# A change to a kernel

A Trainium2 kernel in raw Bass. Each change is traced through the code before it is run; then its result is given, and at the end why.

## The kernel

This version passes the check below. Parts that the changes do not touch are left out, as marked.

~~~python
from contextlib import ExitStack
import concourse.bass as bass
from concourse import mybir
F32, F16, BF16, I32 = mybir.dt.float32, mybir.dt.float16, mybir.dt.bfloat16, mybir.dt.int32
ALU = mybir.AluOpType
ACT = mybir.ActivationFunctionType
AX = mybir.AxisListType
P = 128
B, T, D, E = 16, 512, 512, 1024
NT, NC, NE = T // P, D // P, E // P
HEADS = (16, 8)
EPS = 1e-5
XS = 2048.0
PS = 16384.0
ROOT = 22.63
MASKED = -3.0e38
WK, WQ, WV, WO = range(4)
HI, LO = 0, 1
G, LNB, FS, FB, BK, BE = 0, 4, 8, 12, 16, 20
NV = 28
PRODUCTS = ((HI, HI), (HI, LO), (LO, HI))
PROJ, TR, TAIL = 0, 3, 5
def build(nc, x, cond, mask0, mask1, w, vec, out):
    with ExitStack() as ctx:
        def sb(name, shape, dt):
            return ctx.enter_context(nc.sbuf_tensor(name, shape, dt))
        def sem(name):
            return ctx.enter_context(nc.semaphore(name))
        wsp = [sb(f"wsp{L}", [P, 4, 2, NC, D], F16) for L in range(2)]
        xin = [sb(f"xin{L}", [P, NT, D], F32) for L in range(2)]
        xr = [sb(f"xr{L}", [P, NT, D], F32) for L in range(2)]
        xh = sb("xh", [P, NT, D], F32)
        yh = sb("yh", [P, NT, D], F32)
        xT = sb("xT", [P, 2, NC, T], F16)
        kf = sb("kf", [P, NC, T], F32)
        qf = sb("qf", [P, NT, D], F32)
        Ks = sb("Ks", [P, 2, NT, D], F16)
        Vs = sb("Vs", [P, 2, NT, D], F16)
        qT = sb("qT", [P, 2, NC, T], F16)
        hT = sb("hT", [P, 2, NC, T], F16)
        af = sb("af", [P, D], F32)
        As = sb("As", [P, 2, D], F16)
        vtmp = sb("vtmp", [P, 2, D], F32)
        z = sb("z", [P, 2, T], F32)
        th = sb("th", [P, 2, T], F32)
        madd = sb("madd", [P, T], F32)
        bc = [sb(f"bc{L}", [P, 3, D], F32) for L in range(2)]
        diag = [sb(f"diag{L}", [P, D], BF16) for L in range(2)]
        ident = sb("ident", [P, P], F32)
        rows = sb("rows", [2 * NV, P], F32)
        cols = sb("cols", [P, 2 * NV], F32)
        embT = sb("embT", [P, NE, B], F32)
        tab = [sb(f"tab{L}", [P, B, 12], F32) for L in range(2)]
        film_t = sb("film_t", [P, 2, NC, B], F32)
        vms = sb("vms", [P, NT], F32)
        ghs = sb("ghs", [P, 8], F32)
        sc = [sb(f"sc{L}", [P, 40], F32) for L in range(2)]
        gs = sb("gs", [P, 4, NC], F32)
        gabs = sb("gabs", [P, NC], F32)
        kam = sb("kam", [P, 2, NC], F32)
        bkp = sb("bkp", [P, 2, NC], F32)
        kbias = sb("kbias", [P, NC], F32)
        nan0 = sb("nan0", [P, 2], F32)
        nkmax = sb("nkmax", [P, NC], F32)
        ksum = sb("ksum", [P, NC], F32)
# ... lines 66 to 79 left out
        ps = ctx.enter_context(nc.psum_tensor("ps", [P, 8, 512], F32))
        AM, AR, S, INV = 0, 6, 12, 18
        CK, CQ, CV, CO, EPSY = 24, 25, 26, 27, 28
        TMP = 30
        FILM, VAL = 4, 5
        def raw(m):
            return wsp[1][:, m].rearrange("p a k n -> p (a k n)").bitcast(F32).rearrange("p (k n) -> p k n", k=NC)
        stage = (xr[1][:, :, :], xin[1][:, :, :])
        def wraw(L, m):
            return raw(m) if L == 0 else stage[m % 2]
        def quarter(i):
            return stage[i % 2].rearrange("p t n -> p (t n)").rearrange("p (k n) -> p k n", k=NE)
        s_x, s_rows, s_bc, s_small, s_mask, s_zero = sem("s_x"), sem("s_rows"), sem("s_bc"), sem("s_small"), sem("s_mask"), sem("s_zero")
        s_w0 = [sem(f"s_w0_{m}") for m in range(4)]
        s_stage = [sem("s_stageA"), sem("s_stageB")]
# ... lines 95 to 101 left out
        act_xhi, act_kf, act_ke, act_khi, act_qe, act_qhi, act_vhi = (sem(f"act_{n}") for n in ("xhi", "kf", "ke", "khi", "qe", "qhi", "vhi"))
        act_ahi, act_yh, act_z, act_th, act_hhi = (sem(f"act_{n}") for n in ("ahi", "yh", "z", "th", "hhi"))
        dve_xst, dve_xag, dve_xvar, dve_xh, dve_xlo = (sem(f"dve_{n}") for n in ("xst", "xag", "xvar", "xh", "xlo"))
        dve_kmax, dve_ksum, dve_klo, dve_kb, dve_kb1 = (sem(f"dve_{n}") for n in ("kmax", "ksum", "klo", "kb", "kb1"))
        dve_q, dve_qmax, dve_qs, dve_rq, dve_qlo = (sem(f"dve_{n}") for n in ("q", "qmax", "qs", "rq", "qlo"))
        dve_v, dve_vlo, dve_af, dve_alo = (sem(f"dve_{n}") for n in ("v", "vlo", "af", "alo"))
        dve_yst, dve_yag, dve_yvar, dve_ynb = (sem(f"dve_{n}") for n in ("yst", "yag", "yvar", "ynb"))
        dve_h, dve_o = sem("dve_h"), sem("dve_o")
        pool_vm, pool_gh, pool_km, pool_kn, pool_qs, pool_qn, pool_xr, pool_xstd, pool_ystd, pool_madd, pool_hlo = (
            sem(f"pool_{n}") for n in ("vm", "gh", "km", "kn", "qs", "qn", "xr", "xstd", "ystd", "madd", "hlo"))
        def c1(L, j):
            return sc[L][:, j:j + 1]
        def heads(ap, L):
            return ap.rearrange("p (h e) -> p h e", h=HEADS[L])
        def per_head(ap, L):
            return ap[:, 0:HEADS[L]].rearrange("p (h e) -> p h e", e=1).to_broadcast((P, HEADS[L], D // HEADS[L]))
        x_rows = x.rearrange("b (t p) d -> b p t d", p=P)
        out_rows = out.rearrange("b (t p) d -> b p t d", p=P)
        def reused(u, n):
            return not (isinstance(u, int) and u < n)
        def count(eng, n):
            return n if isinstance(n, int) else eng.snap(eng.to_reg(n))
        block = ctx.enter_context(nc.Block())
        @block.sync
        def _(sp):
            for t in range(NT):
                sp.sem_inc(s_store[t], 16)
            sp.dma_start(xin[0][:, :, :], x_rows[0]).then_inc(s_x, 16)
            for L in range(2):
                r = NV * L
                for name, n in (("g", 4), ("lnb", 4), ("fs", 4), ("fb", 4), ("bk", 4), ("be", 8)):
                    sp.dma_start(rows[r:r + n, :], vec[L][name].rearrange("(r p) -> r p", p=P)).then_inc(s_rows, 16)
                    r += n
            for m in range(4):
                sp.dma_start(raw(m), w[0][m].rearrange("(k p) n -> p k n", p=P)).then_inc(s_w0[m], 16)
                if m == 0:
                    sp.dma_start(vtmp[0:B, 0, :].bitcast(I32), mask0).then_inc(s_small, 16)
                    sp.dma_start(vtmp[0:B, 1, :], mask1).then_inc(s_small, 16)
                    sp.dma_start(z[0:B, :, :].rearrange("p a n -> p (a n)"), cond).then_inc(s_small, 16)
                    sp.dma_start(madd[:, :].bitcast(I32), mask0[0:1, :].to_broadcast((P, T))).then_inc(s_mask, 16)
                    for L in range(2):
                        for j, name in enumerate(("bq", "bv", "bo")):
                            sp.dma_start(bc[L][:, j, :], vec[L][name].rearrange("(a n) -> a n", a=1).to_broadcast((P, D))).then_inc(s_bc, 16)
            def load_mask(u, L, b, tests):
                n0 = count(sp, 4 * u)
                n1 = count(sp, tests)
                sp.wait_ge(s_rows, 16 * 12)
                sp.wait_ge(pool_km, n0)
                sp.wait_ge(dve_kb, n1)
                if L == 1:
                    sp.dma_start(madd[:, :], mask1[bass.ds(b, 1), :].to_broadcast((P, T))).then_inc(s_mask, 16)
                else:
                    sp.dma_start(madd[:, :].bitcast(I32), mask0[bass.ds(b, 1), :].to_broadcast((P, T))).then_inc(s_mask, 16)
            def load_x(b, before):
                n0 = count(sp, 4 * before + 4)
                n1 = count(sp, 4 * before + 4)
                sp.wait_ge(s_rows, 16 * 12)
                sp.wait_ge(dve_xh, n0)
                sp.wait_ge(pool_xr, n1)
                sp.dma_start(xin[0][:, :, :], x_rows[b]).then_inc(s_x, 16)
            def load_stage(j):
# ... lines 163 to 172 left out
                if 4 <= j < 8:
                    sp.dma_start(stage[j % 2], w[1][j - 4].rearrange("(k p) n -> p k n", p=P)).then_inc(s_stage[j % 2], 16)
                else:
                    L, q = (0, j) if j < 4 else (1, j - 8)
                    sp.dma_start(quarter(j), w[L][4].rearrange("(k p) n -> p k n", p=P)[:, :, 256 * q:256 * q + 256]).then_inc(s_stage[j % 2], 16)
            load_stage(0)
# ... lines 179 to 184 left out
            def store(b, u):
                for t in range(NT):
                    n = count(sp, 4 * u + t + 1)
                    sp.wait_ge(s_rows, 16 * 12)
                    sp.wait_ge(dve_o, n)
                    sp.dma_start(out_rows[b][:, t, :], xr[1][:, t, :]).then_inc(s_store[t], 16)
# ... lines 191 to 201 left out
        def _(pool):
            def tt(o, a, b, op):
                return nc.gpsimd.tensor_tensor(o, a, b, op)
            pool.memset(ident[:, :], 0.0).then_inc(pool_const, 1)
# ... lines 206 to 222 left out
            def bounds(L, js):
                for j in js:
                    pool.wait_ge(dve_am, 5 * L + j + 1)
                    pool.partition_all_reduce(c1(L, AR + j), c1(L, AM + j), P, bass.bass_isa.ReduceOp.max).then_inc(pool_am, 1)
            def mask_add(u, L):
                n = count(pool, 16 * (u + 1))
                pool.wait_ge(pool_const, 4)
                pool.wait_ge(s_mask, n)
                if L == 0:
                    pool.tensor_scalar(madd[:, :], madd[:, :].bitcast(I32), 1.0, MASKED, ALU.is_equal, ALU.mult).then_inc(pool_madd, 1)
                else:
                    pool.tensor_scalar(madd[:, :], madd[:, :], 1.0, 1.0e6, ALU.subtract, ALU.mult).then_inc(pool_madd, 1)
            def x_std(u):
                pool.wait_ge(dve_xvar, u + 1)
                tt(xr_std[:, :], xvar[:, :], mhalf[:, :], ALU.pow).then_inc(pool_xstd, 1)
            def prepare(u, L, b):
                x_std(u)
                mask_add(u, L)
            def residual(u, L, b, t):
                if L == 1:
                    pool.wait_ge(s_store[t], 16 * (b + 1))
                tt(xr[L][:, t, :], xin[L][:, t, :], bc[L][:, 2, :], ALU.add).then_inc(pool_xr, 1)
            def step(u, A, Bu, N, between=None):
                late = Bu is not None and A is not None and A[0] == Bu[0]
                u_is_0 = Bu is None
                v = u - 1
                def key_mask(c):
                    pool.wait_ge(act_kf, 4 * u + c + 1)
                    if c == 0:
                        pool.wait_ge(pool_madd, u + 1)
                    tt(kf[:, c, :], kf[:, c, :], madd[:, :], ALU.add).then_inc(pool_km, 1)
                def key_norm(c):
                    if c == 0:
                        n = count(pool, u + 1)
                        pool.wait_ge(pool_const, 4)
                        pool.wait_ge(dve_ksum, n)
                    pool.tensor_scalar(kf[:, c, :], kf[:, c, :], rk[:, c:c + 1], PS, ALU.mult, ALU.mult).then_inc(pool_kn, 1)
                def query_shift(t):
                    pool.wait_ge(dve_qmax, 4 * u + t + 1)
                    tt(heads(qf[:, t, :], A[0]), heads(qf[:, t, :], A[0]), per_head(nqmax[:, t], A[0]), ALU.add).then_inc(pool_qs, 1)
                def query_norm(t):
                    pool.wait_ge(dve_rq, 4 * u + t + 1)
                    pool.wait_ge(act_qe, 4 * u + t + 1)
                    tt(heads(qf[:, t, :], A[0]), heads(qf[:, t, :], A[0]), per_head(rq[:, t], A[0]), ALU.mult).then_inc(pool_qn, 1)
                def h_lo(c):
                    pool.wait_ge(act_hhi, 4 * v + c + 1)
                    tt(hT[:, LO, c, :], z[:, c % 2, :], hT[:, HI, c, :], ALU.subtract).then_inc(pool_hlo, 1)
                def y_std(t):
                    pool.wait_ge(dve_yvar, 4 * v + t + 1)
                    tt(yr_std[:, t:t + 1], yvar[:, t:t + 1], mhalf[:, 0:1], ALU.pow).then_inc(pool_ystd, 1)
                if A:
                    if u_is_0:
                        pool.wait_ge(dve_prep, 1)
                        pool.wait_ge(s_bc, 16 * 6)
                    else:
                        pool.wait_ge(dve_prep, A[0] + 1)
                        pool.wait_ge(act_vhi, 4 * u)
                        pool.wait_ge(dve_vlo, 4 * u)
                    pool.tensor_copy(vms[:, :], tab[A[0]][:, bass.ds(A[1], 1), 0:4].rearrange("p a c -> p (a c)")).then_inc(pool_vm, 1)
                if Bu:
                    pool.wait_ge(dve_film, Bu[0] + 1)
                    if reused(u, 2):
                        pool.wait_ge(act_z, 4 * v)
                    pool.tensor_copy(ghs[:, :], tab[Bu[0]][:, bass.ds(Bu[1], 1), 4:12].rearrange("p a c -> p (a c)")).then_inc(pool_gh, 1)
                if A:
                    if A[0] == 0:
                        pool.wait_ge(s_x, 16 * (A[1] + 1))
                    if reused(u, 2) and not late:
                        pool.wait_ge(dve_o, 4 * v)
                    key_mask(0)
# ... lines 293 to 359 left out
        def _(act):
            def split_weights(L, ms):
                for m in ms:
                    act.wait_ge(dve_scale, 4 * L + m + 1)
                    if L == 1:
                        act.wait_ge(pe_bias, 3)
                        act.wait_ge(dve_wlo, 4)
                    for k in range(NC):
                        last = nc.scalar.activation(wsp[L][:, m, HI, k, :], wraw(L, m)[:, k, :], ACT.Copy, scale=gs[:, m, k:k + 1])
                    last.then_inc(act_whi, 1)
            def prepare(u):
                for j in range(NC):
                    act.wait_ge(pe_xt, 4 * u + j + 1)
                    if j == 0 and reused(u, 1):
                        act.wait_ge(pe_v, 4 * u)
                    nc.scalar.activation(xT[:, HI, j, :], ps[:, TR + j % 2, :], ACT.Copy).then_inc(act_xhi, 1)
            def step(u, A, Bu, N, between=None):
                v = u - 1
                def keys(c):
                    act.wait_ge(pe_k, 4 * u + c + 1)
                    if c == 0:
                        act.wait_ge(dve_prep, A[0] + 1)
                        if A[0] == 0:
                            act.wait_ge(dve_kb, A[1] + 1)
                        if Bu:
                            act.wait_ge(pe_kt, 4 * u)
                    bias = kbias if A[0] == 0 else bkp[:, 1]
                    nc.scalar.activation(kf[:, c, :], ps[:, PROJ + c % 3, :], ACT.Identity, bias=bias[:, c:c + 1],
                                         scale=c1(A[0], CK)).then_inc(act_kf, 1)
                def key_exp(c):
                    act.wait_ge(dve_kmax, 4 * u + c + 1)
                    nc.scalar.activation(kf[:, c, :], kf[:, c, :], ACT.Exp, bias=nkmax[:, c:c + 1],
                                         accum_out=ksum[:, c:c + 1]).then_inc(act_ke, 1)
                def y_norm(t):
                    act.wait_ge(dve_ynb, 4 * v + t + 1)
                    if t == 0 and reused(u, 2):
                        act.wait_ge(pe_yt, 4 * v)
                    nc.scalar.activation(yh[:, t, :], ps[:, TAIL + (1 + t) % 3, :], ACT.Identity, bias=ynb[:, t:t + 1],
                                         scale=yr_std[:, t:t + 1]).then_inc(act_yh, 1)
                def query_exp(t):
                    act.wait_ge(pool_qs, 4 * u + t + 1)
                    nc.scalar.activation(qf[:, t, :], qf[:, t, :], ACT.Exp).then_inc(act_qe, 1)
                def film_in(c):
                    act.wait_ge(pe_yt, 4 * v + c + 1)
                    if c == 0:
                        act.wait_ge(pool_gh, v + 1)
                    if c >= 2 or reused(u, 2):
                        act.wait_ge(pool_hlo, 4 * v + c - 1)
                    nc.scalar.activation(z[:, c % 2, :], ps[:, TR + c % 2, :], ACT.Identity, bias=ghs[:, 4 + c:5 + c],
                                         scale=ghs[:, c:c + 1]).then_inc(act_z, 1)
                def tanh(c):
                    act.wait_ge(act_z, 4 * v + c + 1)
                    if c >= 2 or reused(u, 2):
                        act.wait_ge(dve_h, 4 * v + c - 1)
                    nc.scalar.activation(th[:, c % 2, :], z[:, c % 2, :], ACT.Tanh, scale=c1(Bu[0], INV + FILM)).then_inc(act_th, 1)
                def h_hi(c):
                    act.wait_ge(dve_h, 4 * v + c + 1)
                    if c == 0 and reused(u, 2):
                        act.wait_ge(pe_o, 4 * v)
                    nc.scalar.activation(hT[:, HI, c, :], z[:, c % 2, :], ACT.Copy).then_inc(act_hhi, 1)
                def k_hi(t):
                    act.wait_ge(pe_kt, 4 * u + t + 1)
                    nc.scalar.activation(Ks[:, HI, t, :], ps[:, TR + t % 2, :], ACT.Copy).then_inc(act_khi, 1)
                def v_hi(t):
                    act.wait_ge(dve_v, 4 * u + t + 1)
                    if t == 0:
                        act.wait_ge(pool_vm, u + 1)
                        if Bu:
                            act.wait_ge(pe_at, u)
                    nc.scalar.activation(Vs[:, HI, t, :], vtmp[:, t % 2, :], ACT.Copy, scale=vms[:, t:t + 1]).then_inc(act_vhi, 1)
                def q_hi(c):
                    act.wait_ge(pe_qt, 4 * u + c + 1)
                    if c == 0 and Bu:
                        act.wait_ge(pe_y, 4 * u)
                    nc.scalar.activation(qT[:, HI, c, :], ps[:, TR + c % 2, :], ACT.Copy, scale=PS).then_inc(act_qhi, 1)
                if A:
                    keys(0)
                if Bu:
                    act.wait_ge(dve_af, v + 1)
                    if reused(u, 2):
                        act.wait_ge(pe_y, 4 * v)
                    nc.scalar.activation(As[:, HI, :], af[:, :], ACT.Copy).then_inc(act_ahi, 1)
                if A:
                    key_exp(0)
# ... lines 444 to 449 left out
                    key_exp(2)
                    keys(3)
                if Bu:
                    y_norm(1)
                    y_norm(2)
                if A:
                    key_exp(3)
                    query_exp(0)
                if Bu:
                    y_norm(3)
                if A:
                    query_exp(1)
                    query_exp(2)
                if Bu:
                    film_in(0)
                    film_in(1)
                    tanh(0)
                    tanh(1)
                if A:
                    query_exp(3)
                if Bu:
                    h_hi(0)
                    h_hi(1)
                    film_in(2)
                    film_in(3)
                    tanh(2)
                    tanh(3)
                if A:
                    v_hi(0)
                if Bu:
                    h_hi(2)
                    h_hi(3)
                if A:
                    k_hi(0)
                    k_hi(1)
                    v_hi(1)
                    k_hi(2)
                    k_hi(3)
                    v_hi(2)
                    q_hi(0)
                    q_hi(1)
                    v_hi(3)
                    if between:
                        between()
                    q_hi(2)
                    q_hi(3)
                    if N:
                        prepare(u + 1)
            act.wait_ge(dve_pro, 2)
            nc.scalar.activation(th[0:B, :, :].rearrange("p a n -> p (a n)"), z[0:B, :, :].rearrange("p a n -> p (a n)"),
                                 ACT.Tanh).then_inc(act_pro, 1)
            prepare(0)
            split_weights(0, (WK, WQ, WV))
            step(0, (0, 0), None, None)
            split_weights(0, (WO,))
            prepare(1)
            step(1, (0, 1), (0, 0), None, between=lambda: split_weights(1, (WK, WQ, WV, WO)))
            prepare(2)
            with act.Fori(1, B - 1) as i:
                step(2 * i, (1, i - 1), (0, i), (0, i + 1))
                step(2 * i + 1, (0, i + 1), (1, i - 1), (1, i))
            step(30, (1, 14), (0, 15), None)
            prepare(31)
            step(31, (1, 15), (1, 14), None)
            step(32, None, (1, 15), None)
        @block.vector
        def _(dve):
            ts, stt, tt = nc.vector.tensor_scalar, nc.vector.scalar_tensor_tensor, nc.vector.tensor_tensor
            steps = [0]
            def link(ins):
                steps[0] += 1
                ins.then_inc(dve_pro, 1)
                dve.wait_ge(dve_pro, steps[0])
            def power(L, src, j):
                bits = c1(L, TMP).bitcast(I32)
                link(ts(c1(L, TMP), src, 2.0 ** -20, None, ALU.max))
                link(ts(bits, bits, 0x7F800000, None, ALU.bitwise_and))
                link(ts(c1(L, S + j).bitcast(I32), bits, -1.0, float(268 << 23), ALU.mult, ALU.add))
                link(ts(c1(L, INV + j).bitcast(I32), bits, float(14 << 23), None, ALU.subtract))
            def split_weights(L, ms):
                g = cols[:, NV * L + G:NV * L + G + NC]
                for m in ms:
                    if L == 0:
                        dve.wait_ge(s_w0[m], 16)
                    else:
                        dve.wait_ge(s_stage[m % 2], 16 * (3 + m // 2))
                    link(nc.vector.tensor_reduce(kam[:, 0, :], wraw(L, m), AX.X, ALU.max, apply_absolute_value=True))
                    if m != WO:
                        link(tt(kam[:, 0, :], kam[:, 0, :], gabs[:, :], ALU.mult))
                    nc.vector.reduce_max(c1(L, AM + m), kam[:, 0, :], AX.X).then_inc(dve_am, 1)
                    dve.wait_ge(pool_am, 5 * L + m + 1)
                    power(L, c1(L, AR + m), m)
                    if m != WO:
                        ins = ts(gs[:, m, :], g, c1(L, S + m), None, ALU.mult)
                    else:
                        ins = ts(gs[:, m, :], ident[:, 0:NC], 0.0, c1(L, S + m), ALU.mult, ALU.add)
                    ins.then_inc(dve_scale, 1)
                    dve.wait_ge(dve_scale, 4 * L + m + 1)
                    dve.wait_ge(act_whi, 4 * L + m + 1)
                    for k in range(NC):
                        ins = stt(wsp[L][:, m, LO, k, :], wraw(L, m)[:, k, :], gs[:, m, k:k + 1], wsp[L][:, m, HI, k, :],
                                  ALU.mult, ALU.subtract)
                    ins.then_inc(dve_wlo, 1)
                    if m == WK:
                        dve.wait_ge(pe_bias, 3 * L + 1)
                        link(tt(bkp[:, L, :], ps[:, TAIL, 0:NC], cols[:, NV * L + BK:NV * L + BK + NC], ALU.add))
                        link(ts(c1(L, CK), c1(L, INV + WK), 1.0 / XS, None, ALU.mult))
                    elif m == WQ:
                        dve.wait_ge(pe_bias, 3 * L + 2)
                        dve.wait_ge(s_bc, 16 * 6)
                        link(tt(bc[L][:, 0, :], ps[:, TAIL + 1, :], bc[L][:, 0, :], ALU.add))
                        link(ts(c1(L, CQ), c1(L, INV + WQ), 1.0 / XS, None, ALU.mult))
                    elif m == WV:
                        dve.wait_ge(pe_bias, 3 * L + 3)
                        link(tt(bc[L][:, 1, :], ps[:, TAIL + 2, :], bc[L][:, 1, :], ALU.add))
                        link(ts(c1(L, CV), c1(L, INV + WV), 1.0 / XS, None, ALU.mult))
                        link(nc.vector.tensor_reduce(c1(L, TMP + 1), bc[L][:, 1, :], AX.X, ALU.max, apply_absolute_value=True))
                        link(stt(c1(L, TMP + 1), c1(L, AR + WV), float(D), c1(L, TMP + 1), ALU.mult, ALU.add))
                        power(L, c1(L, TMP + 1), VAL)
                        link(ts(c1(L, TMP + 2), c1(L, S + VAL), PS, None, ALU.mult))
                        link(tt(c1(L, TMP + 2), c1(L, TMP + 2), c1(L, TMP + 2), ALU.mult))
                        link(ts(c1(L, EPSY), c1(L, TMP + 2), EPS, None, ALU.mult))
                        link(ts(tab[L][:, :, 0:NT], tab[L][:, :, 0:NT], c1(L, S + VAL), None, ALU.mult))
                        nc.vector.tensor_copy(c1(L, TMP + 3), c1(L, EPSY)).then_inc(dve_prep, 1)
            def film(L):
# ... lines 575 to 577 left out
                for c in range(NC):
                    nc.vector.tensor_scalar(film_t[:, 0, c, :], f[:, c, :], cols[:, c0 + BE + c:c0 + BE + c + 1], 1.0, ALU.add, ALU.add)
                    ins = ts(film_t[:, 1, c, :], f[:, NC + c, :], cols[:, c0 + BE + NC + c:c0 + BE + NC + c + 1], None, ALU.add)
                link(ins)
                for c in range(NC):
                    ts(tab[L][:, :, 4 + c], film_t[:, 0, c, :], cols[:, c0 + FS + c:c0 + FS + c + 1], 0.5, ALU.mult, ALU.mult)
                    ins = stt(film_t[:, 1, c, :], film_t[:, 0, c, :], cols[:, c0 + FB + c:c0 + FB + c + 1], film_t[:, 1, c, :], ALU.mult, ALU.add)
                link(ins)
                for c in range(NC):
# ... lines 587 to 589 left out
                gain, shift = tab[L][:, :, 4:8], tab[L][:, :, 8:12]
                link(stt(a, gain, -1.0, gain, ALU.mult, ALU.max))
                link(stt(b, shift, -1.0, shift, ALU.mult, ALU.max))
                link(ts(film_t[:, 1, :, :], film_t[:, 1, :, :], 2.0, None, ALU.mult))
                link(stt(film_t[:, 0, :, :], film_t[:, 0, :, :], 2.0 * ROOT, film_t[:, 1, :, :], ALU.mult, ALU.add))
                nc.vector.reduce_max(c1(L, AM + FILM), film_t[:, 0, :, :].rearrange("p c b -> p (c b)"), AX.X).then_inc(dve_am, 1)
                dve.wait_ge(pool_am, 5 * L + 5)
                power(L, c1(L, AR + FILM), FILM)
                link(ts(tab[L][:, :, 4:12], tab[L][:, :, 4:12], c1(L, S + FILM), None, ALU.mult))
                tt(c1(L, CO), c1(L, INV + WO), c1(L, INV + FILM), ALU.mult).then_inc(dve_film, 1)
                dve.wait_ge(dve_film, L + 1)
            def x_stats(u, L, b, t, tails):
                if t == 0:
                    if L == 0:
                        dve.wait_ge(s_x, 16 * (b + 1))
                    else:
                        dve.wait_ge(dve_o, 4 * tails)
                nc.vector.bn_stats(xbs[:, t, :], xin[L][:, t, :]).then_inc(dve_xst, 1)
            def x_mean(u):
                for t in range(NT):
                    nc.vector.bn_aggr(xmv[:, t, :], xbs[:, t, :]).then_inc(dve_xag, 1)
                dve.wait_ge(dve_xag, 4 * u + 4)
                ts(xvar[:, :], xmv[:, :, 1], EPS, XS ** -2, ALU.add, ALU.mult).then_inc(dve_xvar, 1)
            def x_norm(u, L, t):
                if t == 0:
                    dve.wait_ge(pool_xstd, u + 1)
                    if reused(u, 1):
                        dve.wait_ge(pe_xt, 4 * u)
                ts(xh[:, t, :], xin[L][:, t, :], xmv[:, t, 0:1], xr_std[:, t:t + 1], ALU.subtract, ALU.mult).then_inc(dve_xh, 1)
            def x_lo(u, j):
                dve.wait_ge(act_xhi, 4 * u + j + 1)
                stt(xT[:, LO, j, :], ps[:, TR + j % 2, :], 1.0, xT[:, HI, j, :], ALU.mult, ALU.subtract).then_inc(dve_xlo, 1)
            def all_masked(u, b):
                dve.wait_ge(pool_madd, u + 1)
                nc.vector.reduce_max(nan0[:, 0:1], madd[:, :], AX.X).then_inc(dve_kb1, 1)
                dve.wait_ge(dve_kb1, 2 * b + 1)
                ts(nan0[:, 1:2], nan0[:, 0:1], 10.0, 0.0, ALU.mult, ALU.mult).then_inc(dve_kb1, 1)
                dve.wait_ge(dve_kb1, 2 * b + 2)
                ts(kbias[:, :], bkp[:, 0, :], nan0[:, 1:2], None, ALU.add).then_inc(dve_kb, 1)
            def step(u, A, Bu, N, between=None):
                v = u - 1
                def key_max(c, stats=False):
                    dve.wait_ge(pool_km, 4 * u + c + 1)
                    if stats:
                        dve.wait_ge(dve_xst, 4 * u + 8)
                    nc.vector.reduce_max(nkmax[:, c:c + 1], kf[:, c, :], AX.X, negate=True).then_inc(dve_kmax, 1)
                def y_stats(t):
                    dve.wait_ge(pe_y, 4 * v + t + 1)
                    nc.vector.bn_stats(ybs[:, t, :], ps[:, TAIL + (1 + t) % 3, :]).then_inc(dve_yst, 1)
                    n = count(dve, 4 * v + t + 1)
                    dve.wait_ge(s_rows, 16 * 12)
                    dve.wait_ge(dve_yst, n)
                    nc.vector.bn_aggr(ymv[:, t, :], ybs[:, t, :]).then_inc(dve_yag, 1)
                    dve.wait_ge(dve_yag, 4 * v + t + 1)
                    ts(yvar[:, t:t + 1], ymv[:, t, 1:2], c1(Bu[0], EPSY), None, ALU.add).then_inc(dve_yvar, 1)
                def y_shift(t):
                    dve.wait_ge(pool_ystd, 4 * v + t + 1)
                    stt(ynb[:, t:t + 1], ymv[:, t, 0:1], -1.0, yr_std[:, t:t + 1], ALU.mult, ALU.mult).then_inc(dve_ynb, 1)
                def query(t):
                    dve.wait_ge(pe_q, 4 * u + t + 1)
                    if t == 0 and Bu:
                        dve.wait_ge(pe_qt, 4 * u)
                    stt(qf[:, t, :], ps[:, PROJ + (4 + t) % 3, :], c1(A[0], CQ), bc[A[0]][:, 0, :], ALU.mult, ALU.add).then_inc(dve_q, 1)
                    dve.wait_ge(dve_q, 4 * u + t + 1)
                    nc.vector.reduce_max(nqmax[:, t, 0:HEADS[A[0]]], heads(qf[:, t, :], A[0]), AX.X, negate=True).then_inc(dve_qmax, 1)
                def query_sum(t):
                    dve.wait_ge(act_qe, 4 * u + t + 1)
                    h = HEADS[A[0]]
                    nc.vector.reduce_sum(qsum[:, t, 0:h], heads(qf[:, t, :], A[0]), AX.X).then_inc(dve_qs, 1)
                    dve.wait_ge(dve_qs, 4 * u + t + 1)
                    nc.vector.reciprocal(rq[:, t, 0:h], qsum[:, t, 0:h]).then_inc(dve_rq, 1)
                def silu(c):
                    dve.wait_ge(act_th, 4 * v + c + 1)
                    stt(z[:, c % 2, :], th[:, c % 2, :], 1.0, z[:, c % 2, :], ALU.add, ALU.mult).then_inc(dve_h, 1)
                def value(t):
                    dve.wait_ge(pe_v, 4 * u + t + 1)
                    if t >= 2 or Bu:
                        dve.wait_ge(dve_vlo, 4 * u + t - 1)
                    stt(vtmp[:, t % 2, :], ps[:, PROJ + (8 + t) % 3, :], c1(A[0], CV), bc[A[0]][:, 1, :], ALU.mult, ALU.add).then_inc(dve_v, 1)
                def v_lo(t):
                    dve.wait_ge(act_vhi, 4 * u + t + 1)
                    stt(Vs[:, LO, t, :], vtmp[:, t % 2, :], vms[:, t:t + 1], Vs[:, HI, t, :], ALU.mult, ALU.subtract).then_inc(dve_vlo, 1)
                def k_lo(t):
                    dve.wait_ge(act_khi, 4 * u + t + 1)
                    stt(Ks[:, LO, t, :], ps[:, TR + t % 2, :], 1.0, Ks[:, HI, t, :], ALU.mult, ALU.subtract).then_inc(dve_klo, 1)
                def q_lo(c):
                    dve.wait_ge(act_qhi, 4 * u + c + 1)
                    stt(qT[:, LO, c, :], ps[:, TR + c % 2, :], PS, qT[:, HI, c, :], ALU.mult, ALU.subtract).then_inc(dve_qlo, 1)
                def output(t):
                    dve.wait_ge(pe_o, 4 * v + t + 1)
                    L, b = Bu
                    if t == 0:
                        dve.wait_ge(pool_xr, 4 * u + 4 if L == 0 and A and A[0] == 1 else 4 * v + 4)
                        if L == 0 and isinstance(u, int) and u == 1:
                            dve.wait_ge(pe_film, 8)
                    dst = xin[1] if L == 0 else xr[1]
                    stt(dst[:, t, :], ps[:, TAIL + (5 + t) % 3, :], c1(L, CO), xr[L][:, t, :], ALU.mult, ALU.add).then_inc(dve_o, 1)
                if A:
                    key_max(0)
                if Bu:
                    dve.wait_ge(pe_at, v + 1)
                    if reused(u, 2):
                        dve.wait_ge(dve_alo, v)
                    stt(af[:, :], ps[:, TAIL, :], 1.0 / PS, diag[Bu[0]][:, :], ALU.mult, ALU.mult).then_inc(dve_af, 1)
                    dve.wait_ge(act_ahi, v + 1)
                    tt(As[:, LO, :], af[:, :], As[:, HI, :], ALU.subtract).then_inc(dve_alo, 1)
                if N:
                    x_stats(u + 1, *N, 0, v)
# ... lines 698 to 776 left out
                    x_lo(u + 1, 1)
                if Bu:
                    output(2)
                if N:
                    if N[0] == 0:
                        all_masked(u + 1, N[1])
                    x_lo(u + 1, 2)
                    x_lo(u + 1, 3)
                if Bu:
                    output(3)
            def prepare(u, L, b):
                for t in range(NT):
                    x_stats(u, L, b, t, u - 1)
                dve.wait_ge(dve_xst, 4 * u + 4)
                x_mean(u)
                for t in range(NT):
                    x_norm(u, L, t)
                for j in range(NC):
                    x_lo(u, j)
            dve.wait_ge(s_small, 48)
            link(ts(vtmp[0:B, 0, :], vtmp[0:B, 0, :].bitcast(I32), 1.0, -1.0, ALU.is_equal, ALU.mult))
            zc, tc = z[0:B, :, :].rearrange("p a n -> p (a n)"), th[0:B, :, :].rearrange("p a n -> p (a n)")
            link(ts(zc, zc, 0.5, None, ALU.mult))
            link(ts(vtmp[0:B, 0, :], vtmp[0:B, 0, :], 1.0, None, ALU.add))
            dve.wait_ge(act_pro, 1)
            link(stt(zc, tc, 1.0, zc, ALU.add, ALU.mult))
            dve.wait_ge(pe_pro, 1)
            link(nc.vector.tensor_copy(cols[:, :], ps[:, TR, 0:2 * NV]))
            dve.wait_ge(pe_pro, 2)
            link(nc.vector.tensor_copy(embT[:, :, :], ps[:, TR + 1, 0:NE * B].rearrange("p (k b) -> p k b", k=NE)))
            for L in range(2):
                c = (NE + NT * L) * B
                link(nc.vector.tensor_copy(tab[L][:, :, 0:NT], ps[:, TR + 1, c:c + NT * B].rearrange("p (t b) -> p b t", t=NT)))
            def norm_vectors(L):
                g, b = (cols[:, NV * L + j:NV * L + j + NC] for j in (G, LNB))
                link(stt(gabs[:, :], g, -1.0, g, ALU.mult, ALU.max))
                link(nc.vector.tensor_copy(af[:, :].rearrange("p (k n) -> p k n", k=NC),
                                           b.rearrange("p (k n) -> p k n", n=1).to_broadcast((P, NC, P))))
                nc.vector.tensor_copy(c1(L, TMP + 4), gabs[:, 0:1]).then_inc(dve_bias, 1)
            def second_layer():
                norm_vectors(1)
                split_weights(1, (WK, WQ, WV, WO))
                film(1)
# ... lines 820 to 838 left out
        def _(pe):
            mm = nc.tensor.matmul
            def prepare(u):
                for j in range(NC):
                    x_transpose(u, j)
            def x_transpose(u, j):
                if j == 0:
                    pe.wait_ge(dve_xh, 4 * u + 4)
                if j >= 2:
                    pe.wait_ge(dve_xlo, 4 * u + j - 1)
                elif reused(u, 1):
                    pe.wait_ge(dve_qlo, 4 * u - 1 + j)
                for t in range(NT):
                    last = nc.tensor.transpose(ps[:, TR + j % 2, P * t:P * t + P], xh[:, t, P * j:P * j + P], ident[:, :])
                last.then_inc(pe_xt, 1)
            def bias(L):
                for m in (WK, WQ, WV):
                    if L == 0:
                        pe.wait_ge(s_w0[m], 16)
                    else:
                        pe.wait_ge(s_stage[m % 2], 16 * (3 + m // 2))
                    pe.wait_ge(dve_bias, L + 1)
                    W = wraw(L, m)
                    if m == WK:
                        for c in range(NC):
                            for k in range(NC):
                                last = mm(ps[:, TAIL, c:c + 1], W[:, k, P * c:P * c + P], af[:, P * k:P * k + 1],
                                          start=(k == 0), stop=(k == NC - 1))
                    else:
                        for k in range(NC):
                            last = mm(ps[:, TAIL + m, :], af[:, P * k:P * k + P], W[:, k, :], start=(k == 0), stop=(k == NC - 1))
                    last.then_inc(pe_bias, 1)
            def film(L):
                pe.wait_ge(dve_prep, L + 1)
                for q in range(4):
                    j = q + 8 * L
                    pe.wait_ge(s_stage[j % 2], 16 * (j // 2 + 1))
                    for c in (2 * q, 2 * q + 1):
                        for k in range(NE):
                            last = mm(ps[:, TAIL, B * c:B * c + B], quarter(j)[:, k, P * (c % 2):P * (c % 2) + P], embT[:, k, :],
                                      start=(k == 0), stop=(k == NE - 1))
                    last.then_inc(pe_film, 1)
            def step(u, A, Bu, N, between=None):
                v = u - 1
                def product(bank, stationary, moving):
                    n = 0
                    for a, b in PRODUCTS:
                        for k in range(NC):
                            last = mm(ps[:, bank, :], stationary(a, k), moving(b, k), start=(n == 0), stop=(n == 11))
                            n += 1
                    return last
                def keys(c):
                    if c == 0:
                        pe.wait_ge(dve_xlo, 4 * u + 4)
                        pe.wait_ge(dve_wlo, 4 * A[0] + 1)
                    if c < 3:
                        if Bu:
                            pe.wait_ge(dve_v, 4 * u - 2 + c)
                    else:
                        pe.wait_ge(act_kf, 4 * u + 1)
                    W = wsp[A[0]][:, WK]
                    product(PROJ + c % 3, lambda a, k: W[:, a, k, P * c:P * c + P], lambda b, k: xT[:, b, k, :]).then_inc(pe_k, 1)
                def queries(t):
                    if t < 3:
                        pe.wait_ge(act_kf, 4 * u + t + 2)
                    else:
                        pe.wait_ge(dve_q, 4 * u + 1)
                    if t == 0:
                        pe.wait_ge(dve_wlo, 4 * A[0] + 2)
                    W = wsp[A[0]][:, WQ]
                    product(PROJ + (4 + t) % 3, lambda a, k: xT[:, a, k, P * t:P * t + P], lambda b, k: W[:, b, k, :]).then_inc(pe_q, 1)
                def values(t):
                    if t < 3:
                        pe.wait_ge(dve_q, 4 * u + t + 2)
                    else:
                        pe.wait_ge(dve_v, 4 * u + 1)
                    if t == 0:
                        pe.wait_ge(dve_wlo, 4 * A[0] + 3)
                    W = wsp[A[0]][:, WV]
                    product(PROJ + (8 + t) % 3, lambda a, k: xT[:, a, k, P * t:P * t + P], lambda b, k: W[:, b, k, :]).then_inc(pe_v, 1)
                def attention():
                    pe.wait_ge(dve_vlo, 4 * v + 4)
                    pe.wait_ge(dve_klo, 4 * v + 4)
                    if reused(u, 2):
                        pe.wait_ge(dve_o, 4 * v - 2)
                    st, mv = (Vs, Ks) if Bu[0] == 0 else (Ks, Vs)
                    for c in range(NC):
                        n = 0
# ... lines 927 to 932 left out
                def ys(t):
# ... lines 934 to 936 left out
                    if t < 2:
                        if reused(u, 2):
                            pe.wait_ge(dve_o, 4 * v - 1 + t)
                    elif t == 3:
# ... lines 941 to 946 left out
                def y_transpose(c):
                    if c == 0:
                        pe.wait_ge(act_yh, 4 * v + 4)
                    if c < 2:
                        if not A:
                            pe.wait_ge(dve_qlo, 4 * v + 3 + c)
                    else:
                        pe.wait_ge(act_z, 4 * v + c - 1)
                    for t in range(NT):
                        last = nc.tensor.transpose(ps[:, TR + c % 2, P * t:P * t + P], yh[:, t, P * c:P * c + P], ident[:, :])
                    last.then_inc(pe_yt, 1)
                def k_transpose(t):
                    if t == 0:
                        pe.wait_ge(pool_kn, 4 * u + 4)
                    if t >= 2:
                        pe.wait_ge(dve_klo, 4 * u + t - 1)
                    elif Bu:
                        pe.wait_ge(act_z, 4 * v + 3 + t)
                    for c in range(NC):
                        last = nc.tensor.transpose(ps[:, TR + t % 2, P * c:P * c + P], kf[:, c, P * t:P * t + P], ident[:, :])
                    last.then_inc(pe_kt, 1)
                def q_transpose(c):
                    if c == 0:
                        pe.wait_ge(pool_qn, 4 * u + 4)
                    if c >= 2:
                        pe.wait_ge(dve_qlo, 4 * u + c - 1)
                    else:
                        pe.wait_ge(dve_klo, 4 * u + 3 + c)
                    for t in range(NT):
                        last = nc.tensor.transpose(ps[:, TR + c % 2, P * t:P * t + P], qf[:, t, P * c:P * c + P], ident[:, :])
                    last.then_inc(pe_qt, 1)
                def output(t):
                    if t == 0:
                        pe.wait_ge(pool_hlo, 4 * v + 4)
                        pe.wait_ge(dve_wlo, 4 * Bu[0] + 4)
                    if t < 3:
                        pe.wait_ge(act_yh, 4 * v + t + 2)
                    else:
                        pe.wait_ge(dve_o, 4 * v + 1)
                    W = wsp[Bu[0]][:, WO]
                    product(TAIL + (5 + t) % 3, lambda a, k: hT[:, a, k, P * t:P * t + P], lambda b, k: W[:, b, k, :]).then_inc(pe_o, 1)
                if A:
                    keys(0)
# ... lines 990 to 1049 left out
            pe.wait_ge(s_rows, 16 * 12)
            nc.tensor.transpose(ps[:, TR, 0:2 * NV], rows[:, :], ident[0:2 * NV, 0:2 * NV]).then_inc(pe_pro, 1)
            pe.wait_ge(dve_pro, 4)
            for k in range(NE):
# ... lines 1054 to 1066 left out
            def second_layer():
                pe.wait_ge(act_yh, 4)
                bias(1)
                film(1)
                pe.wait_ge(dve_film, 2)
# ... lines 1072 to 1080 left out
_W = [[f"L0_cond_{n}" for n in ("Wk", "Wq", "Wv", "film_out_W", "film_emb_W")],
      [f"L1_cond_{n}" for n in ("Wk", "Wq", "Wv", "W_out", "W_emb")]]
_VEC = [dict(g="norm_scale", lnb="norm_bias", fs="film_norm_scale", fb="film_norm_bias", bk="bk", be="film_emb_b", bq="bq", bv="bv",
             bo="film_out_b"),
        dict(g="ln_w", lnb="ln_b", fs="ln2_w", fb="ln2_b", bk="bk", be="b_emb", bq="bq", bv="bv", bo="b_out")]
def kernel(**inputs):
# ... lines 1087 to 1092 left out
    def dram(name, shape=None):
        a = _np.ascontiguousarray(inputs[name])
        if shape:
            a = a.reshape(shape)
        arrays[f"in_{name}"] = a
        return nc.dram_tensor(f"in_{name}", a.shape, _mybir.dt.from_np(a.dtype), kind="ExternalInput").ap()
    x, cond = dram("x"), dram("cond_2048")
# ... lines 1100 to 1102 left out
    out = nc.dram_tensor("out_0", (B, T, D), F32, kind="ExternalOutput").ap()
# ... lines 1104 to 1107 left out
~~~

## The check

Each version is built for the chip and then run in the instruction-level simulator with its race detector on. The run must end, and the outputs must be finite and agree with the reference within bounds. A version can fail by a data race, a semaphore race, a deadlock, NaN or inf, wrong values, a read of memory that it has not written, or a refusal by the build. The simulator fills memory that was never written with NaN and refuses most reads of bytes that still belong to an earlier tile.

## Change 1, to the kernel above

~~~diff
--- before.py
+++ after.py
@@ -41,7 +41,7 @@
         af = sb("af", [P, D], F32)
         As = sb("As", [P, 2, D], F16)
         vtmp = sb("vtmp", [P, 2, D], F32)
-        z = sb("z", [P, 2, T], F32)
+        z = sb("z", [P, 3, T], F32)
         th = sb("th", [P, 2, T], F32)
         madd = sb("madd", [P, T], F32)
         bc = [sb(f"bc{L}", [P, 3, D], F32) for L in range(2)]
@@ -137,7 +137,7 @@
                 if m == 0:
                     sp.dma_start(vtmp[0:B, 0, :].bitcast(I32), mask0).then_inc(s_small, 16)
                     sp.dma_start(vtmp[0:B, 1, :], mask1).then_inc(s_small, 16)
-                    sp.dma_start(z[0:B, :, :].rearrange("p a n -> p (a n)"), cond).then_inc(s_small, 16)
+                    sp.dma_start(z[0:B, 0:2, :].rearrange("p a n -> p (a n)"), cond).then_inc(s_small, 16)
                     sp.dma_start(madd[:, :].bitcast(I32), mask0[0:1, :].to_broadcast((P, T))).then_inc(s_mask, 16)
                     for L in range(2):
                         for j, name in enumerate(("bq", "bv", "bo")):
@@ -266,7 +266,7 @@
                     tt(heads(qf[:, t, :], A[0]), heads(qf[:, t, :], A[0]), per_head(rq[:, t], A[0]), ALU.mult).then_inc(pool_qn, 1)
                 def h_lo(c):
                     pool.wait_ge(act_hhi, 4 * v + c + 1)
-                    tt(hT[:, LO, c, :], z[:, c % 2, :], hT[:, HI, c, :], ALU.subtract).then_inc(pool_hlo, 1)
+                    tt(hT[:, LO, c, :], z[:, c % 3, :], hT[:, HI, c, :], ALU.subtract).then_inc(pool_hlo, 1)
                 def y_std(t):
                     pool.wait_ge(dve_yvar, 4 * v + t + 1)
                     tt(yr_std[:, t:t + 1], yvar[:, t:t + 1], mhalf[:, 0:1], ALU.pow).then_inc(pool_ystd, 1)
@@ -403,20 +403,20 @@
                     act.wait_ge(pe_yt, 4 * v + c + 1)
                     if c == 0:
                         act.wait_ge(pool_gh, v + 1)
-                    if c >= 2 or reused(u, 2):
-                        act.wait_ge(pool_hlo, 4 * v + c - 1)
-                    nc.scalar.activation(z[:, c % 2, :], ps[:, TR + c % 2, :], ACT.Identity, bias=ghs[:, 4 + c:5 + c],
+                    if c == 3 or reused(u, 2):
+                        act.wait_ge(pool_hlo, 4 * v + (1 if c == 3 else 0))
+                    nc.scalar.activation(z[:, c % 3, :], ps[:, TR + c % 2, :], ACT.Identity, bias=ghs[:, 4 + c:5 + c],
                                          scale=ghs[:, c:c + 1]).then_inc(act_z, 1)
                 def tanh(c):
                     act.wait_ge(act_z, 4 * v + c + 1)
                     if c >= 2 or reused(u, 2):
                         act.wait_ge(dve_h, 4 * v + c - 1)
-                    nc.scalar.activation(th[:, c % 2, :], z[:, c % 2, :], ACT.Tanh, scale=c1(Bu[0], INV + FILM)).then_inc(act_th, 1)
+                    nc.scalar.activation(th[:, c % 2, :], z[:, c % 3, :], ACT.Tanh, scale=c1(Bu[0], INV + FILM)).then_inc(act_th, 1)
                 def h_hi(c):
                     act.wait_ge(dve_h, 4 * v + c + 1)
                     if c == 0 and reused(u, 2):
                         act.wait_ge(pe_o, 4 * v)
-                    nc.scalar.activation(hT[:, HI, c, :], z[:, c % 2, :], ACT.Copy).then_inc(act_hhi, 1)
+                    nc.scalar.activation(hT[:, HI, c, :], z[:, c % 3, :], ACT.Copy).then_inc(act_hhi, 1)
                 def k_hi(t):
                     act.wait_ge(pe_kt, 4 * u + t + 1)
                     nc.scalar.activation(Ks[:, HI, t, :], ps[:, TR + t % 2, :], ACT.Copy).then_inc(act_khi, 1)
@@ -468,10 +468,10 @@
                 if A:
                     query_exp(3)
                 if Bu:
+                    film_in(2)
+                    film_in(3)
                     h_hi(0)
                     h_hi(1)
-                    film_in(2)
-                    film_in(3)
                     tanh(2)
                     tanh(3)
                 if A:
@@ -496,7 +496,7 @@
                     if N:
                         prepare(u + 1)
             act.wait_ge(dve_pro, 2)
-            nc.scalar.activation(th[0:B, :, :].rearrange("p a n -> p (a n)"), z[0:B, :, :].rearrange("p a n -> p (a n)"),
+            nc.scalar.activation(th[0:B, :, :].rearrange("p a n -> p (a n)"), z[0:B, 0:2, :].rearrange("p a n -> p (a n)"),
                                  ACT.Tanh).then_inc(act_pro, 1)
             prepare(0)
             split_weights(0, (WK, WQ, WV))
@@ -660,7 +660,7 @@
                     nc.vector.reciprocal(rq[:, t, 0:h], qsum[:, t, 0:h]).then_inc(dve_rq, 1)
                 def silu(c):
                     dve.wait_ge(act_th, 4 * v + c + 1)
-                    stt(z[:, c % 2, :], th[:, c % 2, :], 1.0, z[:, c % 2, :], ALU.add, ALU.mult).then_inc(dve_h, 1)
+                    stt(z[:, c % 3, :], th[:, c % 2, :], 1.0, z[:, c % 3, :], ALU.add, ALU.mult).then_inc(dve_h, 1)
                 def value(t):
                     dve.wait_ge(pe_v, 4 * u + t + 1)
                     if t >= 2 or Bu:
@@ -795,7 +795,7 @@
                     x_lo(u, j)
             dve.wait_ge(s_small, 48)
             link(ts(vtmp[0:B, 0, :], vtmp[0:B, 0, :].bitcast(I32), 1.0, -1.0, ALU.is_equal, ALU.mult))
-            zc, tc = z[0:B, :, :].rearrange("p a n -> p (a n)"), th[0:B, :, :].rearrange("p a n -> p (a n)")
+            zc, tc = z[0:B, 0:2, :].rearrange("p a n -> p (a n)"), th[0:B, :, :].rearrange("p a n -> p (a n)")
             link(ts(zc, zc, 0.5, None, ALU.mult))
             link(ts(vtmp[0:B, 0, :], vtmp[0:B, 0, :], 1.0, None, ALU.add))
             dve.wait_ge(act_pro, 1)
~~~

### Trace

1. Hunks in diff order, facts only.
 - `z` grows from `[P, 2, T]` to `[P, 3, T]` F32, so 4096 becomes 6144 bytes per partition.
 - The `cond` load on SP goes to `z[0:B, 0:2, :]`; `s_small` is unchanged.
 - `h_lo` on Pool reads `z[:, c % 3, :]`.
 - `film_in` on ACT writes `z[:, c % 3, :]`. Its guard becomes `if c == 3 or reused(u, 2)`, waiting for `pool_hlo` at `4 * v + (1 if c == 3 else 0)`.
 - `tanh` and `h_hi` on ACT read slot `c % 3`. `th` keeps `c % 2`.
 - The ACT order changes: `film_in(2)` and `film_in(3)` now stand before `h_hi(0)` and `h_hi(1)`.
 - The prologue tanh, and `zc` on DVE, use `z[0:B, 0:2, :]`.
 - `silu` on DVE uses `z[:, c % 3, :]` with `th[:, c % 2, :]`.

2. Does the larger `z` still fit? Bytes per partition:
 - `wsp` 65536, `xin` 16384 and `xr` 16384 make 98304.
 - Nine tensors of 8192 (`xh`, `yh`, `xT`, `kf`, `qf`, `Ks`, `Vs`, `qT`, `hT`) add 73728, giving 172032.
 - `af` 2048, `As` 2048, `vtmp` 4096, `z` 6144, `th` 4096 and `madd` 2048 add 20480, giving 192512.
 - `bc` 12288 and `diag` 2048 give 206848.
 - `ident` 512, `rows` 512, `cols` 224, `embT` 512, `tab` 1536 and `film_t` 512 add 3808, giving 210656.
 - `vms` 16, `ghs` 32, `sc` 320, `gs` 64, `gabs` 16, `kam` 32, `bkp` 32, `kbias` 16, `nan0` 8, `nkmax` 16 and `ksum` 16 add 568, giving 211224.
 
 Lines 66 to 79 are left out. The names used but not declared in print are `xbs`, `xmv`, `xvar`, `xr_std`, `mhalf`, `rk`, `nqmax`, `qsum`, `rq`, `ybs`, `ymv`, `yvar`, `yr_std` and `ynb`: fourteen names for fourteen lines. By their indexing they need about 96+32+16+16+16+16+256+256+256+96+32+16+16+16 = 1136 bytes. The sum is about 212360 against 208 KiB = 212992, the usable size that the Trainium skill's SBUF page gives approximately. Rounding the small tensors up to 32 bytes would add about 216 more, giving 212576. The space appears to hold by a few hundred bytes, though the hidden shapes are inferred.

3. Do the prologue views still match? `z[0:B, 0:2, :]` flattens to 1024 contiguous F32, the same first 4096 bytes of the row as before, and equals E = 1024. The `th` view is still 2 × 512. The load, the ACT tanh and `zc` all name the same bytes under the same waits (`s_small` at 48, `dve_pro` at 2, `act_pro` at 1). This is unchanged in meaning.

4. Does every consumer choose the producer's slot? For c = 0, 1, 2, 3 the slots are 0, 1, 2, 0 in `film_in`, `tanh`, `silu`, `h_hi` and `h_lo` alike. Slot 2 is first written by `film_in(2)` and read only after `act_z`, so no unwritten bytes are read. `th` alternates 0, 1, 0, 1 in both `tanh` and `silu`. The operands stay F32 in SBUF from partition 0, legal for Pool, DVE and ACT.

5. Within one step, what must precede the reuse of slot 0 by `film_in(3)`? The readers of `z` for c = 0 are `tanh(0)`, `silu(0)`, `h_hi(0)` and `h_lo(0)`. The wait is `pool_hlo >= 4 * v + 1`. `pool_hlo` gains one per `h_lo`, four per tail step, so it stands at 4v when the previous step's tail is complete. The value 4v + 1 therefore means exactly that this step's `h_lo(0)` has finished. That is the right condition for the data. The question left is whether it can be met from where the instruction now stands.

6. Run ACT's queue for u = 1, v = 0, the first step with a tail (`step(1, (0, 1), (0, 0), None, ...)`). After `query_exp(2)` the order is `film_in(0)`, `film_in(1)`, `tanh(0)`, `tanh(1)`, `query_exp(3)`, `film_in(2)`, `film_in(3)`, `h_hi(0)`, `h_hi(1)`, `tanh(2)`, and so on.
 - `film_in(0)` and `film_in(1)`: `reused(1, 2)` is false, so neither waits for `pool_hlo`. They need `pe_yt` at 1 and 2, and `act_z` reaches 2.
 - `tanh(0)` and `tanh(1)` raise `act_th` to 2; DVE's `silu(0)` can then raise `dve_h`.
 - `film_in(2)`: `pe_yt >= 3`. `y_transpose(2)` needs `act_z >= 1`, already reached. It writes slot 2, with no `pool_hlo` wait at u = 1.
 - `film_in(3)`: `pe_yt >= 4`; `y_transpose(3)` needs `act_z >= 2`, met. Then `act.wait_ge(pool_hlo, 1)`.

7. Who raises `pool_hlo` from 0 to 1? Only `h_lo` increments it in the printed lines. `h_lo(0)` begins with `pool.wait_ge(act_hhi, 4 * v + c + 1)`, here `act_hhi >= 1`. `act_hhi` is raised by `h_hi` alone, and for c = 0 that is `h_hi(0)`, which now follows `film_in(3)` on ACT. Could ACT start it anyway? The Trainium skill's TensorE page says that ACT is strict FIFO and that PE is the only engine that reorders, and a `wait_ge` on ACT's stream holds what follows it.
 
 The cycle is: ACT `film_in(3)` waits for Pool `h_lo(0)`, which waits for ACT `h_hi(0)`, which is behind `film_in(3)`.

8. Could an earlier increment satisfy it? At v = 0 the counter has none: step 0 has `Bu` None, and `h_lo` counts from `4 * v` with v = u − 1 = 0. No tail ran before, so the wait is on a first increment that cannot come. In a middle trip, u = 10 and v = 9, the value is 37 while the completed earlier tails give 36, so the same cycle would recur. At u = 32, v = 31, it would be 125 against 124. In the old order `film_in(2)` waited for the same 4v + 1, but after `h_hi(0)`, so it could be met. The move crosses that dependency.

9. Remaining places, briefly. `film_in(0)` to `film_in(2)` with `reused` wait for 4v, meaning all of the previous tail's `h_lo`, which covers slots 0, 1 and 2. `tanh(2)` waits for `dve_h >= 4v + 1`, which protects `th` slot 0, and `tanh(3)` for 4v + 2. `silu(0)` needs only `act_th`. No new unordered pair appears in these lines, and none of them releases step 7's cycle.

10. Weighing. The tight SBUF total is a possible build refusal, but the sum fits. Indices, views and operands agree. The cycle of step 7 lies wholly in printed lines, holds on every schedule, and is met in the first tail, before any output could be compared. The forecast is a deadlock at u = 1, with ACT held on `pool_hlo >= 1` and Pool held on `act_hhi >= 1`.

Verdict before the run: it deadlocks (chance of passing: 2 in 100).

### Result

The version deadlocked.

~~~text
DeadlockException: Deadlock detected!
simulate(): machine quiescent with 48 timeline(s) still parked — deadlock:
  core 0 I-103: parked on SemWait { wait: SyncWait { sync_type: semaphore, id: 123, ant_name: Some("act_whi"), wait_mode: sem_ge_imm, wait_value: Some(5), wait_reg: None }, receive_overhead_ns: 0 }
  core 0 I-1996: parked on SemWait { wait: SyncWait { sync_type: semaphore, id: 147, ant_name: Some("act_vhi"), wait_mode: sem_ge_imm, wait_value: Some(5), wait_reg: None }, receive_overhead_ns: 7 }
  core 0 I-3646: parked on SemWait { wait: SyncWait { sync_type: semaphore, id: 150, ant_name: Some("act_z"), wait_mode: sem_ge_imm, wait_value: Some(4), wait_reg: None }, receive_overhead_ns: 29 }
[cut]
~~~

## Trying a fix

Step 7's cycle. At u = 1, PE's `k_transpose(1)` wants `act_z` 4, which `film_in(3)` withholds; DVE's `v_lo(0)` wants `act_vhi` 5, behind it on ACT. `act_whi` 5, likely awaited by SP's `load_stage`, is further behind. Only `film_in(3)` reuses slot 0, so only it must follow `h_hi(0)`.

~~~diff
--- before.py
+++ after.py
@@ -470,7 +470,7 @@
                 if Bu:
                     film_in(2)
-                    film_in(3)
                     h_hi(0)
                     h_hi(1)
+                    film_in(3)
                     tanh(2)
                     tanh(3)
~~~

`h_hi(0)` now raises `act_hhi` before ACT waits for `pool_hlo` at 4v + 1, so `h_lo(0)` can free slot 0. `film_in(2)` stays early in slot 2; the parked `act_z` 4 shows that three were reached. No count or size changes, and the build already fitted. What remains is a race the deadlock hid, in left-out queue orders; the printed waits cover all three slots. Chance of passing: 94 in 100.

The patched version passed the check.

The pass confirms that step 7's cycle is gone; the patched version was not run on a chip. The patch cures the fault and gives up only the early place of `film_in(3)`, also behind `h_hi(1)`, which slot 0 does not need. "Only `film_in(3)` reuses slot 0" holds within one tail: the next tail's `film_in(0)` writes it too, under its wait for 4v. The owner of `act_whi` 5 was guessed from left-out lines. The messages name counts, not engines: the owners of `act_z` 4 and `act_vhi` 5 were matched to printed waits. That three `film_in` calls were reached rests on `k_transpose(0)`, which waits for `act_z` 3, standing before `k_transpose(1)` in PE's left-out order. The cycle's own two waits, on `pool_hlo` and `act_hhi`, are not in the part of the message that is shown.

## Why change 1 failed

A wait on an in-order queue can be met only if no increment that it needs depends on an instruction behind it on that queue. The rule rests on the strict FIFO order that the Trainium skill's TensorE page gives for ACT. Before the change, `h_hi(0)` and `h_hi(1)` stood ahead of both late `film_in` calls. A chip would hang too, because the code makes the cycle (not run).

The trace in hindsight. The forecast was right. Step 7 decided it, and step 5 had set the value 4v + 1; both hold.

The printed tensors sum to 211224 bytes. Step 2's last 1136 bytes rested on left-out shapes. The deadlock came in simulation, so the build accepted `z` with three slots, which settles the space doubt. The pass of the patched version supports steps 4 and 9 on slots and reuse, but settles nothing about a chip.

To carry over. When an instruction moves earlier on an in-order queue, follow each of its waits through the other engines to every increment that it needs. Check that no such chain passes through an instruction now behind it on the same queue, even where the wait value is right for the data.
